# A change to a kernel

A Trainium2 kernel in raw Bass. Each change is traced through the code before it is run; then its result is given, and at the end why.

## The inputs

From the reference program:

~~~python
kernel_name = 'mk_decoder_preln_d1_seqx_r8_6cd3f8'
~~~

The reference program's inputs, by name, type and shape:

~~~text
x: float32 [8, 128, 256]
ctx_2048: float32 [8, 128, 256]
L0_attn_Wq: float32 [256, 256]
L0_attn_bq: float32 [256]
L0_attn_Wk: float32 [256, 64]
L0_attn_bk: float32 [64]
L0_attn_Wv: float32 [256, 64]
L0_attn_bv: float32 [64]
L0_attn_Wo: float32 [256, 256]
L0_attn_bo: float32 [256]
L0_ffn_gate_w: float32 [16, 256]
L0_ffn_sgate_w: float32 [1, 256]
L0_ffn_w13: float32 [16, 352, 256]
L0_ffn_w2: float32 [16, 256, 176]
L0_ffn_shared_gate_up_w: float32 [1408, 256]
L0_ffn_shared_down_w: float32 [256, 704]
~~~

## The kernel

This version passes the check below. Parts that the changes do not touch are left out, as marked.

~~~python
from contextlib import ExitStack
import numpy as np
import concourse.bass as bass
from concourse import mybir
F32 = mybir.dt.float32
F32R = mybir.dt.float32r
BF16 = mybir.dt.bfloat16
U32 = mybir.dt.uint32
U16 = mybir.dt.uint16
ALU = mybir.AluOpType
ACT = mybir.ActivationFunctionType
AX = mybir.AxisListType
B, T, D = 8, 128, 256
NH, DH, NG = 16, 16, 4
PAD = 32
BLK = 4
ROWT = 4
STK = 64
KC = D // 128
QKV = NH * DH + 2 * NG * DH
ROT = NH * DH + NG * DH
TOPK = 4
NE, HE, HS = 16, 176, 704
HID = NE * HE + HS
NC = -(-HID // 128)
RING = 4
PARTS = 3
NCO = NE + 1
HALF = 512
NHALF = B * T // HALF
HB = B // NHALF
WROW = KC * 256 + D
SCALE = DH ** -0.5
EPS = 1e-5
MASKED = -1e30
WARM = (11, 2, 10, 3)
def decoder_layer(nc, x_in, ctx_in, wqkv_in, bqkv_in, wo_in, bo_in, rope_in, masks_in, gate_in,
                  chunks_in, select_in, ident_in, iota_in, out):
    ctx = ExitStack()
    with ctx:
        def sb(name, shape, dt=F32):
            return ctx.enter_context(nc.sbuf_tensor(name, shape, dt))
        def bank(name, dt=F32):
            return ctx.enter_context(nc.psum_tensor(name, [128, 2048 // mybir.dt.size(dt)], dt))
        def sem(name):
            return ctx.enter_context(nc.semaphore(name))
        ident = sb("ident", [128, 128])
        ident_b = sb("ident_b", [128, 128], BF16)
        masks = sb("masks", [128, 2, BLK * 128], BF16)
        rope = sb("rope", [128, 2, ROT])
        wqkv = sb("wqkv", [128, KC, QKV])
        bqkv = sb("bqkv", [128, QKV])
# ... lines 53 to 57 left out
        iota = sb("iota", [128, NE])
        expo = sb("expo", [128, B])
        zero_b = sb("zero_b", [128, HALF], BF16)
        x = sb("x", [128, B + 2, D])
# ... lines 62 to 65 left out
        mv1 = sb("mv1", [128, B + 2, 2])
        ve1 = sb("ve1", [128, B])
        rstd1 = sb("rstd1", [128, B + 2])
        xth = sb("xth", [128, KC, B * T], F32R)
        xtl = sb("xtl", [128, KC, B * T], F32R)
        xn1 = sb("xn1", [128, D])
        xt1 = sb("xt1", [128, KC, 128])
        qkv = sb("qkv", [128, QKV])
        turned = sb("turned", [128, ROT])
        swapped = sb("swapped", [128, ROT])
        qk = sb("qk", [128, ROT])
        q_stk = sb("q_stk", [128, NH, STK], F32R)
        k_stk = sb("k_stk", [128, NG, STK], F32R)
        v_pad = sb("v_pad", [128, NG, PAD])
        qt = sb("qt", [128, 2, BLK, 128], F32R)
        kt = sb("kt", [128, 2, 128], F32R)
        xn2 = sb("xn2", [128, D])
        qc_stk = sb("qc_stk", [128, NH, STK], F32R)
        ctx_rows = sb("ctx_rows", [128, D])
        c_stk = sb("c_stk", [128, NH, STK], F32R)
        c_pad = sb("c_pad", [128, BLK, ROWT, PAD])
        qtc = sb("qtc", [128, 2, BLK, 128], F32R)
# ... lines 88 to 91 left out
        values_t = sb("values_t", [128, BLK, 128])
        inv = sb("inv", [128, NH])
        attn = sb("attn", [128, D])
        attn_t = sb("attn_t", [128, KC, 128])
        values_tc = sb("values_tc", [128, BLK, 128])
        inv_c = sb("inv_c", [128, NH])
        attn_c = sb("attn_c", [128, D])
        stat2 = sb("stat2", [128, 2, 6])
# ... lines 100 to 138 left out
        wqkv_loaded = sem("wqkv_loaded")
        rope_loaded = sem("rope_loaded")
        masks_loaded = sem("masks_loaded")
        wo_loaded = sem("wo_loaded")
# ... lines 143 to 148 left out
        stats1_ready = sem("stats1_ready")
        var1_ready = sem("var1_ready")
        rstd1_ready = sem("rstd1_ready")
        xb_ready = sem("xb_ready")
        chain1 = sem("chain1")
# ... lines 154 to 156 left out
        qkv_psum = sem("qkv_psum")
        qkv_ready = sem("qkv_ready")
        rope_step = sem("rope_step")
        v_ready = sem("v_ready")
        qk_ready = sem("qk_ready")
        qk_high = sem("qk_high")
        qk_low = sem("qk_low")
# ... lines 164 to 213 left out
        wl_ready = sem("wl_ready")
        up_psum = sem("up_psum")
        co_psum = sem("co_psum")
        silu_ready = sem("silu_ready")
        gu_ready = sem("gu_ready")
        hid_ready = sem("hid_ready")
        hidh_ready = sem("hidh_ready")
        hidl_ready = sem("hidl_ready")
        down_done = sem("down_done")
        yt_ready = sem("yt_ready")
        y_psum = sem("y_psum")
        y_ready = sem("y_ready")
        y_stored = sem("y_stored")
        block = ctx.enter_context(nc.Block())
        SELF, CROSS = 0, 1
        def store(sp, half, pair):
            m = 2 * half + pair
            sp.wait_ge(y_ready, m + 1)
            b = m * 2
            sp.dma_start(out[b:b + 2].rearrange("b p d -> p b d"), x3[:, b:b + 2, :]).then_inc(y_stored, 16)
        @block.sync
        def _(sp):
            sp.dma_start(x[:, 0:2, :], x_in[0:2].rearrange("b p d -> p b d")).then_inc(x_first, 16)
            sp.dma_start(wqkv[:, :, :], wqkv_in.rearrange("(k p) n -> p k n", p=128)).then_inc(wqkv_loaded, 16)
            sp.dma_start(rope[:, :, :], rope_in).then_inc(rope_loaded, 16)
            sp.dma_start(x[:, 2:B, :], x_in[2:B].rearrange("b p d -> p b d")).then_inc(x_rest, 16)
            sp.dma_start(ctx_sb[:, :, :], ctx_in.rearrange("b p d -> p b d")).then_inc(ctx_loaded, 16)
            sp.dma_start(gate[:, :, :], gate_in.rearrange("(k p) n -> p k n", p=128)).then_inc(gate_loaded, 16)
            sp.dma_start(iota[:, :], iota_in.partition_broadcast(128)).then_inc(gate_loaded, 16)
            def load_chunk(n, c, r):
                if not isinstance(n, int) or n >= RING:
                    sp.wait_ge(wl_ready, n - RING + 1)
                    sp.wait_ge(co_psum, n - RING + 1)
                sp.dma_start(w_raw[:, r, :], chunks_in[bass.ds(c, 1)].rearrange("c p n -> p (c n)")).then_inc(w_loaded[r], 16)
                sp.dma_start(sel[:, r, :].bitcast(U16), select_in[bass.ds(c, 1)].rearrange("c p n -> p (c n)")).then_inc(w_loaded[r], 16)
            for half in range(NHALF):
                for r in range(RING):
                    load_chunk(half * NC + r, r, r)
                with sp.Fori(1, NC // RING) as turn:
                    for r in range(RING):
                        load_chunk(turn * RING + (half * NC + r), turn * RING + r, r)
            for half in range(NHALF):
                for pair in range(2):
                    store(sp, half, pair)
            sp.wait_ge(y_stored, 16 * NHALF * 2)
        @block.gpsimd
        def _(pool):
            pool.memset(zero_b[:, :], 0.0).then_inc(zeros_ready, 1)
            pool.memset(q_stk[:, :, :].bitcast(F32), 0.0).then_inc(pads_ready, 1)
            pool.memset(k_stk[:, :, :].bitcast(F32), 0.0).then_inc(pads_ready, 1)
            pool.memset(v_pad[:, :, :], 1.0).then_inc(pads_ready, 1)
            pool.memset(expo[:, :], -0.5).then_inc(pads_ready, 1)
            pool.memset(rstd1[:, B:B + 2], 0.0).then_inc(pads_ready, 1)
            pool.memset(mv1[:, B:B + 2, :], 0.0).then_inc(pads_ready, 1)
            pool.memset(qc_stk[:, :, :].bitcast(F32), 0.0).then_inc(pads_ready, 1)
            pool.memset(c_stk[:, :, :].bitcast(F32), 0.0).then_inc(pads_ready, 1)
            pool.memset(c_pad[:, :, :, :], 1.0).then_inc(pads_ready, 1)
            pool.memset(x[:, B:B + 2, :], 0.0).then_inc(pads_ready, 1)
            pool.wait_ge(pads_ready, 10)
            pool.wait_ge(var1_ready, 1)
            pool.tensor_tensor(rstd1[:, 0:2], ve1[:, 0:2], expo[:, 0:2], ALU.pow).then_inc(rstd1_ready, 1)
            pool.wait_ge(ident_loaded, 16)
            pool.tensor_copy(ident_b[:, :], ident[:, :]).then_inc(ident_b_ready, 1)
            pool.wait_ge(var1_ready, 2)
            pool.tensor_tensor(rstd1[:, 2:B], ve1[:, 2:B], expo[:, 2:B], ALU.pow).then_inc(rstd1_ready, 1)
            pool.wait_ge(x_first, 16)
            pool.wait_ge(x_rest, 16)
            pool.wait_ge(wo_loaded, 32)
            for b in range(B):
                ins = pool.tensor_tensor(x2[:, b, :], x[:, b, :], bo[:, :], ALU.add)
            ins.then_inc(xb_ready, 1)
            pool.wait_ge(ctx_loaded, 16)
            def inverse_deviation(kind, b):
                pool.wait_ge(ve_ready[kind], b + 1)
                pool.tensor_tensor(rstd2[:, kind:kind + 1], ve2[:, kind:kind + 1], expo[:, 0:1], ALU.pow
                                   ).then_inc(rstd_ready[kind], 1)
            def pad_context(c):
                if not isinstance(c, int) or c:
                    pool.wait_ge(values_psum[CROSS], 2 * c)
                pool.tensor_copy(c_pad[:, :, :, 0:DH],
                                 ctx_sb[:, bass.ds(c, 1), :].rearrange("p b (j g d) -> p (b j) g d", j=BLK, g=ROWT)
                                 ).then_inc(c_pad_ready, 1)
            def stack_context(c):
                first = isinstance(c, int) and c == 0
                source = ctx_sb[:, bass.ds(c, 1), :]
                parts = c_stk[:, :, :].rearrange("p h (s d) -> p h s d", d=DH)
                if not first:
                    pool.wait_ge(ct_psum, 2 * c)
                    pool.wait_ge(ctx_low, c)
                pool.tensor_copy(parts[:, :, 0:3:2, :], source.rearrange("p b (h d) -> p (b h) d", h=NH)
                                 .unsqueeze(2).broadcast_to([128, NH, 2, DH])).then_inc(ctx_high, 1)
                pool.tensor_copy(ctx_rows[:, :], source.rearrange("p b d -> p (b d)")).then_inc(ctx_rows_ready, 1)
                pool.wait_ge(ctx_high, c + 1)
                pool.wait_ge(ctx_rows_ready, c + 1)
                pool.tensor_tensor(parts[:, :, 1, :], ctx_rows[:, :].rearrange("p (h d) -> p h d", h=NH),
                                   parts[:, :, 0, :].bitcast(F32), ALU.subtract).then_inc(ctx_low, 1)
            def iteration(t, cross_on, tail_on):
                if cross_on:
                    pad_context(t - 1)
                if tail_on:
                    inverse_deviation(CROSS, t - 2)
                stack_context(t)
                inverse_deviation(SELF, t)
            iteration(0, False, False)
            iteration(1, True, False)
            with pool.Fori(2, B) as t:
                iteration(t, True, True)
            pad_context(B - 1)
            inverse_deviation(CROSS, B - 2)
            def low_part(n, r):
                pool.wait_ge(wh_ready, n + 1)
                pool.tensor_tensor(w_l[:, r, :], w_raw[:, r, :], w_h[:, r, :].bitcast(F32), ALU.subtract
                                   ).then_inc(wl_ready, 1)
            low_part(0, 0)
            low_part(1, 1)
            inverse_deviation(CROSS, B - 1)
            low_part(2, 2)
            low_part(3, 3)
            with pool.Fori(RING, NHALF * NC, RING) as n:
                for r in range(RING):
                    low_part(n + r, r)
        @block.scalar
        def _(act):
            act.dma_start(ident[:, :], ident_in).then_inc(ident_loaded, 16)
            act.dma_start(bqkv[:, :], bqkv_in.partition_broadcast(128)).then_inc(rope_loaded, 16)
            act.dma_start(masks[:, :, :].bitcast(U16), masks_in).then_inc(masks_loaded, 16)
            act.dma_start(bo[:, :], bo_in.partition_broadcast(128)).then_inc(wo_loaded, 16)
            act.dma_start(wo[:, :, :], wo_in.rearrange("(k p) n -> p k n", p=128)).then_inc(wo_loaded, 16)
            def front_a(f):
                act.wait_ge(xt1_psum, f + 1)
                act.activation(xt1[:, :, :], ps_w[:, 0:KC * 128].rearrange("p (k n) -> p k n", k=KC), ACT.Copy
                               ).then_inc(xt1_ready, 1)
            def front_c(f, u):
                act.wait_ge(q_psum, 2 * f + u + 1)
                act.activation(qt[:, u, :, :], ps_q[:, :].rearrange("p (j n) -> p j n", j=BLK), ACT.Copy, scale=SCALE
                               ).then_inc(qt_ready, 1)
            def cross_q(c, u):
                act.wait_ge(qc_psum, 2 * c + u + 1)
                act.activation(qtc[:, u, :, :], ps_q[:, :].rearrange("p (j n) -> p j n", j=BLK), ACT.Copy, scale=SCALE
                               ).then_inc(qtc_ready, 1)
            def cross_k(c, u):
                act.wait_ge(ct_psum, 2 * c + u + 1)
                act.activation(ktc[:, u, :, :], ps_x[:, :].rearrange("p (j n) -> p j n", j=BLK), ACT.Copy
                               ).then_inc(ktc_ready, 1)
            def exps(kind, b, u):
                for g in (2 * u, 2 * u + 1):
                    act.wait_ge(max_ready[kind], 4 * b + g + 1)
                    for j in range(BLK):
                        ins = act.activation(probs[:, g, j, :], ps_s[g][:, 128 * j:128 * j + 128], ACT.Exp,
                                             bias=neg_max[:, g, j:j + 1])
                    ins.then_inc(probs_ready[kind], 1)
            def take_probs_t(kind, b, g):
                act.wait_ge(probs_t_psum[kind], 4 * b + g + 1)
                act.activation(probs_t[:, g, :, :], ps_s[g].rearrange("p (j n) -> p j n", j=BLK), ACT.Copy
                               ).then_inc(probs_t_ready[kind][g // 2], 1)
            def take_values(kind, b):
                act.wait_ge(values_psum[kind], 2 * b + 2)
                act.activation((values_t if kind == SELF else values_tc)[:, :, :],
                               ps_o[:, :].rearrange("p (j n) -> p j n", j=BLK), ACT.Copy).then_inc(values_taken[kind], 1)
            def take_attn_t(b):
                act.wait_ge(attn_t_psum, b + 1)
                act.activation(attn_t[:, :, :], ps_x[:, 0:KC * 128].rearrange("p (k n) -> p k n", k=KC), ACT.Copy
                               ).then_inc(attn_t_ready, 1)
            def take_xth(b, source):
                act.wait_ge(xt3_psum, b + 1)
                act.activation(xth[:, :, bass.ds(b * T, T)],
                               source[:, 0:KC * 128].rearrange("p (k n) -> p k n", k=KC), ACT.Copy
                               ).then_inc(xth_ready, 1)
            def take_logits_t(half):
                act.wait_ge(lt_psum, half + 1)
                act.activation(logits_t[:, half * HALF:(half + 1) * HALF], ps_w[0:NCO + 1, :], ACT.Copy
                               ).then_inc(lt_ready, 1)
            def route_exps(half):
                bs = slice(half * HB, (half + 1) * HB)
                act.wait_ge(shifted_ready, half + 1)
                act.activation(ex[:, bs, :], ex[:, bs, :], ACT.Exp).then_inc(exps_ready, 1)
                act.activation(ex_g[:, bs], logits[:, bs, NE], ACT.Exp, scale=-1.0).then_inc(exps_ready, 1)
            def take_coefs(half):
                act.wait_ge(coef_psum, half + 1)
                act.activation(coef_t[:, half * HALF:(half + 1) * HALF], ps_w[0:PARTS * NCO, :].bitcast(BF16)[:, 0:HALF],
                               ACT.Copy).then_inc(coef_t_ready, 1)
            def iteration(t, cross_on, tail_on):
                if tail_on:
                    take_values(CROSS, t - 2)
                exps(SELF, t, 0)
                front_a(t + 1)
                if cross_on:
                    cross_k(t - 1, 0)
                    cross_q(t - 1, 0)
                exps(SELF, t, 1)
                if cross_on:
                    cross_k(t - 1, 1)
                    cross_q(t - 1, 1)
                take_probs_t(SELF, t, 2)
                take_values(SELF, t)
                if tail_on:
                    take_xth(t - 2, ps_x)
                if cross_on:
                    exps(CROSS, t - 1, 0)
                    exps(CROSS, t - 1, 1)
                take_attn_t(t)
                front_c(t + 1, 0)
                if cross_on:
                    take_probs_t(CROSS, t - 1, 2)
                front_c(t + 1, 1)
# ... lines 419 to 425 left out
            def high_part(n, r, m):
                act.wait_ge(w_loaded[r], 32 * (m + 1))
                if not isinstance(n, int) or n >= RING:
                    act.wait_ge(down_done, n - RING + 1)
                act.activation(w_h[:, r, :], w_raw[:, r, :], ACT.Copy).then_inc(wh_ready, 1)
# ... lines 431 to 443 left out
            take_values(CROSS, B - 1)
            take_coefs(0)
            def chunk(n, k, q, ahead=True):
                if ahead:
                    r = (k + 2) % RING
                    high_part(n + 2, r, q + (k + 2) // RING)
                act.wait_ge(up_psum, 2 * n + 1)
                if not isinstance(n, int) or n >= 2:
                    act.wait_ge(gu_ready, n - 1)
                act.activation(silu[:, k % 2, :], ps_g[k % 2][:, :], ACT.Silu).then_inc(silu_ready, 1)
                act.wait_ge(hid_ready, n + 1)
                if not isinstance(n, int) or n >= 2:
                    act.wait_ge(down_done, n - 1)
                act.activation(hid_h[:, k % 2, :], hid[:, k % 2, :], ACT.Copy).then_inc(hidh_ready, 1)
            turns = NC // RING
            for half in range(NHALF):
                if half == 0:
                    for k in range(RING):
                        chunk(k, k, 0)
                        if k == 0:
                            take_xth(B - 1, ps_w)
                        if k == 1:
                            take_logits_t(1)
                        if k == 2:
                            route_exps(1)
                    first = 1
                else:
                    first = 0
                with act.Fori(first, turns - 1) as i:
                    q = half * turns + i
                    for k in range(RING):
                        chunk(q * RING + k, k, q)
                q = half * turns + turns - 1
                for k in range(RING):
                    chunk(q * RING + k, k, q, ahead=half == 0 or k < RING - 2)
                    if half == 0 and k == 2:
                        take_coefs(1)
                act.wait_ge(down_done, (half + 1) * NC)
                act.activation(y_t[:, 0, :], ps_y[0][:, :], ACT.Copy).then_inc(yt_ready, 1)
        @block.vector
        def _(dve):
            def one(ap, i):
                return ap[:, bass.ds(i, 1), :].rearrange("p b d -> p (b d)")
            links = [0]
            def link(ins):
                links[0] += 1
                ins.then_inc(chain1, 1)
                dve.wait_ge(chain1, links[0])
            def first_norms(bs):
                done = bs.start
                for b in range(bs.start, bs.stop):
                    dve.bn_stats(stat1[:, b, :], x[:, b, :]).then_inc(stats1_ready, 1)
                for b in range(bs.start, bs.stop):
                    dve.wait_ge(stats1_ready, done + b + 1)
                    dve.bn_aggr(mv1[:, b, :], stat1[:, b, :]).then_inc(stats1_ready, 1)
                dve.wait_ge(stats1_ready, 2 * bs.stop)
                dve.tensor_scalar(ve1[:, bs], mv1[:, bs, 1], EPS, None, ALU.add).then_inc(var1_ready, 1)
            def front_n(f):
                dve.wait_ge(xt1_psum, f)
                dve.tensor_scalar(xn1[:, :], one(x, f), mv1[:, bass.ds(f, 1), 0], rstd1[:, bass.ds(f, 1)], ALU.subtract, ALU.mult).then_inc(xn1_ready, 1)
            def front_r(f):
                dve.wait_ge(qkv_psum, f + 1)
                dve.tensor_tensor(qkv[:, :], ps_w[:, 0:QKV], bqkv[:, :], ALU.add).then_inc(qkv_ready, 1)
                dve.wait_ge(qkv_ready, f + 1)
                halves = qkv[:, 0:ROT].rearrange("p (h s i) -> p h s i", s=2, i=DH // 2)
                sines = rope[:, 1, :].rearrange("p (h s i) -> p h s i", s=2, i=DH // 2)
                turn = swapped[:, :].rearrange("p (h s i) -> p h s i", s=2, i=DH // 2)
                dve.tensor_tensor(turned[:, :], qkv[:, 0:ROT], rope[:, 0, :], ALU.mult).then_inc(rope_step, 1)
                dve.tensor_tensor(turn[:, :, 0, :], halves[:, :, 1, :], sines[:, :, 0, :], ALU.mult).then_inc(rope_step, 1)
                dve.tensor_tensor(turn[:, :, 1, :], halves[:, :, 0, :], sines[:, :, 1, :], ALU.mult).then_inc(rope_step, 1)
            def front_p(f):
                nq = NH * DH
                dve.wait_ge(rope_step, 3 * (f + 1))
                dve.tensor_tensor(qk[:, :], turned[:, :], swapped[:, :], ALU.add).then_inc(qk_ready, 1)
                queries = qk[:, 0:nq].rearrange("p (h d) -> p h d", h=NH)
                keys = qk[:, nq:ROT].rearrange("p (h d) -> p h d", h=NG)
                q_parts = q_stk[:, :, :].rearrange("p h (s d) -> p h s d", d=DH)
                k_parts = k_stk[:, :, :].rearrange("p h (s d) -> p h s d", d=DH)
                dve.wait_ge(qk_ready, f + 1)
                dve.tensor_copy(q_parts[:, :, 0:2, :], queries.unsqueeze(2).broadcast_to([128, NH, 2, DH])
                                ).then_inc(qk_high, 1)
                dve.tensor_copy(k_parts[:, :, 0:3:2, :], keys.unsqueeze(2).broadcast_to([128, NG, 2, DH])
                                ).then_inc(qk_high, 1)
                dve.wait_ge(qk_high, 2 * f + 2)
                dve.tensor_tensor(q_parts[:, :, 2, :], queries, q_parts[:, :, 0, :].bitcast(F32), ALU.subtract
                                  ).then_inc(qk_low, 1)
                dve.tensor_tensor(k_parts[:, :, 1, :], keys, k_parts[:, :, 0, :].bitcast(F32), ALU.subtract
                                  ).then_inc(qk_low, 1)
            def front_v(f):
                if not isinstance(f, int) or f:
                    dve.wait_ge(values_psum[SELF], 2 * f)
                dve.tensor_copy(v_pad[:, :, 0:DH], qkv[:, ROT:QKV].rearrange("p (g d) -> p g d", g=NG)
                                ).then_inc(v_ready, 1)
            def front_k(f):
                dve.wait_ge(k_psum, f + 1)
                dve.tensor_copy(kt[:, :, :], ps_w[:, 0:256].rearrange("p (u n) -> p u n", u=2)).then_inc(kt_ready, 1)
            def row_max(kind, b, u):
                for g in (2 * u, 2 * u + 1):
                    dve.wait_ge(scores_psum[kind], 4 * b + g + 1)
                    dve.tensor_reduce(neg_max[:, g, :], ps_s[g].rearrange("p (j n) -> p j n", j=BLK), AX.X, ALU.max,
                                      negate=True).then_inc(max_ready[kind], 1)
            def take_probs_t(kind, b, g):
                dve.wait_ge(probs_t_psum[kind], 4 * b + g + 1)
                dve.tensor_copy(probs_t[:, g, :, :], ps_s[g].rearrange("p (j n) -> p j n", j=BLK)
                                ).then_inc(probs_t_ready[kind][g // 2], 1)
            def normalise(kind, b, inverse, result):
                dve.wait_ge(rows_psum[kind], b + 1)
                heads = ps_o[:, :].rearrange("p (h c) -> p h c", h=NH)
                dve.reciprocal(inverse[:, :], heads[:, :, DH]).then_inc(inv_ready[kind], 1)
                dve.wait_ge(inv_ready[kind], b + 1)
                if kind == SELF:
                    heads = heads.rearrange("p (j g) c -> p j g c", j=BLK)
                    dve.tensor_tensor(result[:, :].rearrange("p (g j d) -> p j g d", g=NG, j=BLK), heads[:, :, :, 0:DH],
                                      inverse[:, :].rearrange("p (j g) -> p j g", j=BLK).unsqueeze(3).broadcast_to([128, BLK, NG, DH]),
                                      ALU.mult).then_inc(attn_ready[kind], 1)
                else:
                    dve.tensor_tensor(result[:, :].rearrange("p (h d) -> p h d", h=NH), heads[:, :, 0:DH],
                                      inverse[:, :].unsqueeze(2).broadcast_to([128, NH, DH]), ALU.mult
                                      ).then_inc(attn_ready[kind], 1)
            def carry_wait(i):
                dve.memset(spare[:, i:i + 1], 0.0)
            def statistics(kind, b):
                rows, rows_ready = ((x2, x2_ready), (x3, x3_ready))[kind]
                dve.wait_ge(rows_ready, b + 1)
                carry_wait(2 * kind)
                dve.bn_stats(stat2[:, kind, :], one(rows, b)).then_inc(stat_ready[kind], 1)
                dve.wait_ge(stat_ready[kind], b + 1)
                carry_wait(2 * kind + 1)
                dve.bn_aggr(mv2[:, kind, :], stat2[:, kind, :]).then_inc(mv_ready[kind], 1)
                dve.wait_ge(mv_ready[kind], b + 1)
                dve.tensor_scalar(ve2[:, kind:kind + 1], mv2[:, kind, 1:2], EPS, None, ALU.add
                                  ).then_inc(ve_ready[kind], 1)
            def cross_rows(b):
                normalise(CROSS, b, inv_c, attn_c)
                dve.wait_ge(attn_ready[CROSS], b + 1)
                dve.tensor_tensor(one(x3, b), attn_c[:, :], one(x2, b), ALU.add).then_inc(x3_ready, 1)
            def third_norm(b):
                dve.wait_ge(rstd_ready[CROSS], b + 1)
                dve.tensor_scalar(xn3[:, :], one(x3, b), mv2[:, CROSS, 0:1], rstd2[:, CROSS:CROSS + 1],
                                  ALU.subtract, ALU.mult).then_inc(xn3_ready, 1)
            def second_norm(b):
                dve.wait_ge(rstd_ready[SELF], b + 1)
                dve.tensor_scalar(xn2[:, :], one(x2, b), mv2[:, SELF, 0:1], rstd2[:, SELF:SELF + 1],
                                  ALU.subtract, ALU.mult).then_inc(xn2_ready, 1)
            def stack_queries(b):
                queries = xn2[:, :].rearrange("p (h d) -> p h d", h=NH)
                parts = qc_stk[:, :, :].rearrange("p h (s d) -> p h s d", d=DH)
                dve.wait_ge(xn2_ready, b + 1)
                dve.tensor_copy(parts[:, :, 0:2, :], queries.unsqueeze(2).broadcast_to([128, NH, 2, DH])
                                ).then_inc(xn2_high, 1)
                dve.wait_ge(xn2_high, b + 1)
                dve.tensor_tensor(parts[:, :, 2, :], queries, parts[:, :, 0, :].bitcast(F32), ALU.subtract
                                  ).then_inc(xn2_low, 1)
            def take_xtl(b, source):
                dve.wait_ge(xth_ready, b + 1)
                cols = bass.ds(b * T, T)
                dve.tensor_tensor(xtl[:, :, cols], source[:, 0:KC * 128].rearrange("p (k n) -> p k n", k=KC),
                                  xth[:, :, cols].bitcast(F32), ALU.subtract).then_inc(xtl_ready, 1)
            def iteration(t, cross_on, tail_on):
                if cross_on:
                    second_norm(t - 1)
                row_max(SELF, t, 0)
                if cross_on:
                    stack_queries(t - 1)
                row_max(SELF, t, 1)
                if tail_on:
                    cross_rows(t - 2)
                if not cross_on:
                    dve.wait_ge(x_rest, 16)
                    first_norms(slice(2, B))
                if tail_on:
                    statistics(CROSS, t - 2)
                take_probs_t(SELF, t, 0)
                take_probs_t(SELF, t, 1)
                if tail_on:
                    third_norm(t - 2)
                front_r(t + 1)
                take_probs_t(SELF, t, 3)
                if cross_on:
                    row_max(CROSS, t - 1, 0)
                front_p(t + 1)
                if tail_on:
                    take_xtl(t - 2, ps_x)
                if cross_on:
                    row_max(CROSS, t - 1, 1)
                normalise(SELF, t, inv, attn)
                if cross_on:
                    take_probs_t(CROSS, t - 1, 0)
                front_k(t + 1)
                if cross_on:
                    take_probs_t(CROSS, t - 1, 1)
                front_v(t + 1)
                if cross_on:
                    take_probs_t(CROSS, t - 1, 3)
                dve.wait_ge(wo_psum, t + 1)
                if isinstance(t, int):
                    dve.wait_ge(xb_ready, 1)
                dve.tensor_tensor(one(x2, t), ps_w[:, 0:D], one(x2, t), ALU.add).then_inc(x2_ready, 1)
                statistics(SELF, t)
                if isinstance(t, int):
                    dve.wait_ge(rstd1_ready, 2)
                front_n(t + 2)
            dve.wait_ge(x_first, 16)
            dve.wait_ge(pads_ready, 10)
            first_norms(slice(0, 2))
            dve.wait_ge(rstd1_ready, 1)
            front_n(0)
            dve.wait_ge(rope_loaded, 32)
            front_r(0)
            front_p(0)
            front_v(0)
            front_k(0)
            front_n(1)
            iteration(0, False, False)
            dve.wait_ge(gate_loaded, 32)
            dve.tensor_copy(gate_h[:, :, :], gate[:, :, :]).then_inc(gate_h_ready, 1)
            dve.wait_ge(gate_h_ready, 1)
            dve.tensor_tensor(gate_l[:, :, :], gate[:, :, :], gate_h[:, :, :].bitcast(F32), ALU.subtract
                              ).then_inc(gate_l_ready, 1)
            iteration(1, True, False)
            with dve.Fori(2, B) as t:
                iteration(t, True, True)
            def over(ap, n):
                return ap.unsqueeze(2).broadcast_to([128, HB, n])
            def route_shift(half):
                bs = slice(half * HB, (half + 1) * HB)
                dve.wait_ge(logits_psum, half + 1)
                link(dve.tensor_copy(logits[:, bs, :],
                                     ps_w[:, 0:HB * (NCO + 1)].rearrange("p (b e) -> p b e", b=HB)[:, :, 0:NCO]))
                link(dve.tensor_reduce(top_l[:, bs], logits[:, bs, 0:NE], AX.X, ALU.max))
                dve.tensor_tensor(ex[:, bs, :], logits[:, bs, 0:NE], over(top_l[:, bs], NE), ALU.subtract
                                  ).then_inc(shifted_ready, 1)
            def route_top(half):
                bs = slice(half * HB, (half + 1) * HB)
                dve.wait_ge(exps_ready, 2 * half + 2)
                dve.tensor_scalar(ex_g1[:, bs], ex_g[:, bs], 1.0, None, ALU.add).then_inc(chain1, 1)
                dve.tensor_reduce(ex_sum[:, bs], ex[:, bs, :], AX.X, ALU.add).then_inc(chain1, 1)
                links[0] += 2
                for b in range(bs.start, bs.stop):
                    dve.max(top_v[:, b, :], ex[:, b, :]).then_inc(route, 1)
                for b in range(bs.start, bs.stop):
                    dve.wait_ge(route, 2 * bs.start + b - bs.start + 1)
                    dve.max_index(top_i[:, b, :], top_v[:, b, :], ex[:, b, :]).then_inc(route, 1)
                dve.wait_ge(chain1, links[0])
                dve.reciprocal(ex_inv[:, bs], ex_sum[:, bs]).then_inc(chain1, 1)
                dve.reciprocal(coef[:, bs, NE], ex_g1[:, bs]).then_inc(chain1, 1)
                links[0] += 2
                dve.wait_ge(route, 2 * bs.stop)
                link(dve.tensor_copy(top_f[:, bs, :], top_i[:, bs, :]))
            def route_pick(half):
                bs = slice(half * HB, (half + 1) * HB)
                for k in range(TOPK):
                    dve.tensor_tensor(picked[:, k, bs, :], iota[:, :].unsqueeze(1).broadcast_to([128, HB, NE]),
                                      over(top_f[:, bs, k], NE), ALU.is_equal).then_inc(chain1, 1)
                    links[0] += 1
                dve.wait_ge(chain1, links[0])
                for k in range(TOPK):
                    dve.tensor_tensor(picked[:, k, bs, :], picked[:, k, bs, :], over(top_v[:, bs, k], NE), ALU.mult
                                      ).then_inc(chain1, 1)
                    links[0] += 1
                dve.wait_ge(chain1, links[0])
            def route_sum(half):
                bs = slice(half * HB, (half + 1) * HB)
                link(dve.tensor_tensor(picked[:, 0:2, bs, :], picked[:, 0:2, bs, :], picked[:, 2:4, bs, :], ALU.add))
                link(dve.tensor_tensor(picked[:, 0, bs, :], picked[:, 0, bs, :], picked[:, 1, bs, :], ALU.add))
                link(dve.tensor_tensor(coef[:, bs, 0:NE], picked[:, 0, bs, :], over(ex_inv[:, bs], NE), ALU.mult))
            def route_parts(half):
                bs = slice(half * HB, (half + 1) * HB)
                link(dve.tensor_copy(coef_b[:, bs, 0, :], coef[:, bs, :]))
                link(dve.tensor_tensor(coef_r[:, 0, bs, :], coef[:, bs, :], coef_b[:, bs, 0, :], ALU.subtract))
                link(dve.tensor_copy(coef_b[:, bs, 1, :], coef_r[:, 0, bs, :]))
                link(dve.tensor_tensor(coef_r[:, 1, bs, :], coef_r[:, 0, bs, :], coef_b[:, bs, 1, :], ALU.subtract))
                dve.tensor_copy(coef_b[:, bs, 2, :], coef_r[:, 1, bs, :]).then_inc(coef_ready, 1)
            second_norm(B - 1)
# ... lines 718 to 734 left out
            def chunk(n, k):
                dve.wait_ge(silu_ready, n + 1)
                dve.wait_ge(up_psum, 2 * n + 2)
                dve.tensor_tensor(gu[:, k % 2, :], silu[:, k % 2, :], ps_u[k % 2][:, :], ALU.mult).then_inc(gu_ready, 1)
                dve.wait_ge(gu_ready, n + 1)
                dve.wait_ge(co_psum, n + 1)
                if not isinstance(n, int) or n >= 2:
                    dve.wait_ge(hidl_ready, n - 1)
                dve.tensor_tensor(hid[:, k % 2, :], gu[:, k % 2, :], ps_c[:, :], ALU.mult).then_inc(hid_ready, 1)
                dve.wait_ge(hidh_ready, n + 1)
                dve.tensor_tensor(hid_l[:, k % 2, :], hid[:, k % 2, :], hid_h[:, k % 2, :].bitcast(F32), ALU.subtract
                                  ).then_inc(hidl_ready, 1)
            def finish(half):
                dve.wait_ge(down_done, (half + 1) * NC)
                dve.tensor_copy(y_t[:, 1, :], ps_y[1][:, :]).then_inc(yt_ready, 1)
            def sum_rows(half, pair):
                m = 2 * half + pair
                dve.wait_ge(y_psum, m + 1)
                dve.tensor_tensor(x3[:, 2 * m:2 * m + 2, :], ps_t[:, :].rearrange("p (b d) -> p b d", b=2),
                                  x3[:, 2 * m:2 * m + 2, :], ALU.add).then_inc(y_ready, 1)
# ... lines 755 to 778 left out
        def _(pe):
            def front_a(f):
                pe.wait_ge(xn1_ready, f + 1)
                if not isinstance(f, int) or f >= 2:
                    pe.wait_ge(x2_ready, f - 1)
                for k in range(KC):
                    ins = pe.transpose(ps_w[:, 128 * k:128 * k + 128], xn1[:, 128 * k:128 * k + 128], ident[:, :])
                ins.then_inc(xt1_psum, 1)
            def front_b(f):
                pe.wait_ge(xt1_ready, f + 1)
                for k in range(KC):
                    ins = pe.matmul(ps_w[:, 0:QKV], xt1[:, k, :], wqkv[:, k, :], start=k == 0, stop=k == KC - 1)
                ins.then_inc(qkv_psum, 1)
            def stacked(parts, first):
                return parts[:, first:first + 2, :].rearrange("p h s -> p (h s)").bitcast(F32)
            def front_c(f, u):
                pe.wait_ge(qk_low, 2 * f + 2)
                if u:
                    pe.wait_ge(qt_ready, 2 * f + 1)
                elif not isinstance(f, int) or f >= 2:
                    pe.wait_ge(qtc_ready, 2 * (f - 1))
                for j in range(BLK):
                    first = 2 * BLK * u + 2 * j
                    ins = pe.transpose(ps_q[:, 128 * j:128 * j + 128], stacked(q_stk, first), ident[:, :])
                ins.then_inc(q_psum, 1)
                if u == 0:
                    for v in range(2):
                        ins = pe.transpose(ps_w[:, 128 * v:128 * v + 128], stacked(k_stk, 2 * v), ident[:, :])
                    ins.then_inc(k_psum, 1)
            def scores(kind, b, u):
                queries = qt if kind == SELF else qtc
                for g in (2 * u, 2 * u + 1):
                    pe.matmul(ps_s[g], ident_b[:, :], masks[:, kind, :], start=True, stop=False)
                for j in range(BLK):
                    for g in (2 * u, 2 * u + 1):
                        rows = slice(STK * (g % 2), STK * (g % 2) + STK)
                        keys = kt[rows, u, :] if kind == SELF else ktc[rows, u, j, :]
                        ins = pe.matmul(ps_s[g][:, 128 * j:128 * j + 128], queries[rows, u, j, :], keys,
                                        start=False, stop=j == BLK - 1)
                        if j == BLK - 1:
                            ins.then_inc(scores_psum[kind], 1)
            def transpose_probs(kind, b, u):
                for g in (2 * u, 2 * u + 1):
                    pe.wait_ge(probs_ready[kind], 4 * b + g + 1)
                    for j in range(BLK):
                        ins = pe.transpose(ps_s[g][:, 128 * j:128 * j + 128], probs[:, g, j, :], ident[:, :])
                    ins.then_inc(probs_t_psum[kind], 1)
# ... lines 826 to 838 left out
            def turn_values(kind, b):
                pe.wait_ge(values_taken[kind], b + 1)
                for j in range(BLK):
                    ins = pe.transpose(ps_o[:, 128 * j:128 * j + 128], (values_t if kind == SELF else values_tc)[:, j, :],
                                       ident[:, :])
                ins.then_inc(rows_psum[kind], 1)
            def turn_attn(b):
                pe.wait_ge(attn_ready[SELF], b + 1)
                for k in range(KC):
                    ins = pe.transpose(ps_x[:, 128 * k:128 * k + 128], attn[:, 128 * k:128 * k + 128], ident[:, :])
                ins.then_inc(attn_t_psum, 1)
            def project(b):
                pe.wait_ge(attn_t_ready, b + 1)
                pe.wait_ge(kt_ready, b + 2)
                for k in range(KC):
                    ins = pe.matmul(ps_w[:, 0:D], attn_t[:, k, :], wo[:, k, :], start=k == 0, stop=k == KC - 1)
                ins.then_inc(wo_psum, 1)
            def cross_keys(c, u):
                pe.wait_ge(ctx_high, c + 1)
                pe.wait_ge(ctx_low, c + 1)
                if u:
                    pe.wait_ge(ktc_ready, 2 * c + 1)
                else:
                    pe.wait_ge(attn_t_ready, c + 1)
                for j in range(BLK):
                    first = BLK * j + 2 * u
                    ins = pe.transpose(ps_x[:, 128 * j:128 * j + 128], stacked(c_stk, first), ident[:, :])
                ins.then_inc(ct_psum, 1)
            def cross_queries(c, u):
                pe.wait_ge(xn2_low, c + 1)
                if u:
                    pe.wait_ge(qtc_ready, 2 * c + 1)
                else:
                    pe.wait_ge(qt_ready, 2 * (c + 2))
                for j in range(BLK):
                    first = BLK * j + 2 * u
                    ins = pe.transpose(ps_q[:, 128 * j:128 * j + 128], stacked(qc_stk, first), ident[:, :])
                ins.then_inc(qc_psum, 1)
            def third_norm(b, target):
                pe.wait_ge(xn3_ready, b + 1)
                for k in range(KC):
                    ins = pe.transpose(target[:, 128 * k:128 * k + 128], xn3[:, 128 * k:128 * k + 128], ident[:, :])
                ins.then_inc(xt3_psum, 1)
            def iteration(t, cross_on, tail_on):
                c = t - 1
                pe.wait_ge(qt_ready, 2 * t + 1)
                pe.wait_ge(kt_ready, t + 1)
                scores(SELF, t, 0)
                if tail_on:
                    turn_values(CROSS, t - 2)
                pe.wait_ge(qt_ready, 2 * t + 2)
                scores(SELF, t, 1)
                front_a(t + 1)
                if cross_on:
                    cross_keys(c, 0)
                    cross_queries(c, 0)
                transpose_probs(SELF, t, 0)
                front_b(t + 1)
                if cross_on:
                    cross_keys(c, 1)
                    cross_queries(c, 1)
                transpose_probs(SELF, t, 1)
                if cross_on:
                    pe.wait_ge(qtc_ready, 2 * t - 1)
                    pe.wait_ge(ktc_ready, 2 * t - 1)
                    pe.wait_ge(probs_t_ready[SELF][0], 2 * t + 2)
                    scores(CROSS, c, 0)
                if tail_on:
                    pe.wait_ge(attn_ready[CROSS], t - 1)
                values(SELF, t, 0)
                values(SELF, t, 1)
                if cross_on:
                    pe.wait_ge(qtc_ready, 2 * t)
                    pe.wait_ge(ktc_ready, 2 * t)
                if tail_on:
                    third_norm(t - 2, ps_x)
                if cross_on:
                    scores(CROSS, c, 1)
                turn_values(SELF, t)
                if cross_on:
                    transpose_probs(CROSS, c, 0)
                front_c(t + 1, 0)
                if tail_on:
                    pe.wait_ge(xtl_ready, t - 1)
                turn_attn(t)
                if cross_on:
                    transpose_probs(CROSS, c, 1)
                project(t)
                front_c(t + 1, 1)
                if cross_on:
                    values(CROSS, c, 0)
                    values(CROSS, c, 1)
            def three(outs, pairs_h, pairs_l, first, last):
                n = len(pairs_h)
                todo = [(pairs_h[k][0], pairs_h[k][1]) for k in range(n)]
                todo += [(pairs_h[k][0], pairs_l[k][1]) for k in range(n)]
                todo += [(pairs_l[k][0], pairs_h[k][1]) for k in range(n)]
                for i, (w, m) in enumerate(todo):
                    ins = pe.matmul(outs, w, m, start=first and i == 0, stop=last and i == len(todo) - 1,
                                    skip_group_check=not (first and last))
                return ins
            def route_logits(half):
                pe.wait_ge(gate_l_ready, 1)
                pe.wait_ge(xtl_ready, (half + 1) * HB)
                cols = slice(half * HALF, (half + 1) * HALF)
                three(ps_w[0:NCO + 1, :],
                      [(gate_h[:, k, :], xth[:, k, cols]) for k in range(KC)],
                      [(gate_l[:, k, :], xtl[:, k, cols]) for k in range(KC)], True, True).then_inc(lt_psum, 1)
            def turn_logits(half):
                pe.wait_ge(lt_ready, half + 1)
                for i in range(HB):
                    b = half * HB + i
                    ins = pe.transpose(ps_w[:, (NCO + 1) * i:(NCO + 1) * (i + 1)], logits_t[:, T * b:T * b + T],
                                       ident[0:NCO + 1, 0:NCO + 1])
                ins.then_inc(logits_psum, 1)
            def turn_coefs(half):
                pe.wait_ge(coef_ready, half + 1)
                for i in range(HB):
                    ins = pe.transpose(ps_w[0:PARTS * NCO, :].bitcast(BF16)[:, T * i:T * i + T],
                                       coef_b[:, half * HB + i, :, :].rearrange("p s e -> p (s e)"), ident_b[:, :])
                ins.then_inc(coef_psum, 1)
            def keep_clock(n):
                for _ in range(n):
                    pe.matmul(ps_s[0], zero_b[:, 0:128], zero_b[:, :], start=True, stop=True)
# ... lines 963 to 999 left out
            def rows_of(n, k, half, early=False):
                cols = slice(half * HALF, (half + 1) * HALF)
                pe.wait_ge(wl_ready, n + 1)
                for part in range(2):
                    if not early:
                        pe.wait_ge([silu_ready, gu_ready][part], n - 1)
                    weights = [slice(256 * c + 128 * part, 256 * c + 128 * part + 128) for c in range(KC)]
                    three([ps_g, ps_u][part][k % 2][:, :],
                          [(w_h[:, k, weights[c]], xth[:, c, cols]) for c in range(KC)],
                          [(w_l[:, k, weights[c]], xtl[:, c, cols]) for c in range(KC)], True, True).then_inc(up_psum, 1)
            def coefs_of(n, k, half):
                if not isinstance(n, int) or n:
                    pe.wait_ge(hid_ready, n)
                pe.matmul(ps_c[:, :], sel[:, k, :], coef_t[:, half * HALF:(half + 1) * HALF], start=True, stop=True
                          ).then_inc(co_psum, 1)
            def up(n, k, half):
                rows_of(n, k, half)
                coefs_of(n, k, half)
            def down(n, k, last=False):
                pe.wait_ge(hidl_ready, n + 1)
                for m in range(KC):
                    rows = slice(KC * 256 + 128 * m, KC * 256 + 128 * m + 128)
                    ins = three(ps_y[m][:, :], [(w_h[:, k, rows], hid_h[:, k % 2, :])],
                                [(w_l[:, k, rows], hid_l[:, k % 2, :])], False, last)
                ins.then_inc(down_done, 1)
            def open_rows():
                for m in range(KC):
                    pe.matmul(ps_y[m][:, :], zero_b[0:1, 0:128], zero_b[0:1, :], start=True, stop=False,
                              skip_group_check=True)
# ... lines 1029 to 1087 left out
def bf16_bits(table):
    return (table.astype(np.float32).view(np.uint32) >> 16).astype(np.uint16)
def lay_out(inputs):
    a = {k: np.asarray(v) for k, v in inputs.items()}
    f = np.float32
    got = {"x_in": a["x"], "ctx_in": a["ctx_2048"]}
    heads = np.arange(NH).reshape(2, 2, BLK).transpose(0, 2, 1).reshape(-1)
    columns = (heads[:, None] * DH + np.arange(DH)).reshape(-1)
    got["wqkv_in"] = np.concatenate([a["L0_attn_Wq"][:, columns], a["L0_attn_Wk"], a["L0_attn_Wv"]], axis=1)
    got["bqkv_in"] = np.concatenate([a["L0_attn_bq"][columns], a["L0_attn_bk"], a["L0_attn_bv"]])
    got["wo_in"] = a["L0_attn_Wo"]
    got["bo_in"] = a["L0_attn_bo"]
    half = DH // 2
    freq = (1.0 / f(10000.0) ** (np.arange(half, dtype=f) * f(2.0) / f(DH))).astype(f)
    angle = (np.arange(T, dtype=f)[:, None] * freq[None, :]).astype(f)
    cos, sin = np.cos(angle).astype(f), np.sin(angle).astype(f)
    heads = ROT // DH
    got["rope_in"] = np.stack([np.tile(np.concatenate([cos, cos], 1), (1, heads)),
                               np.tile(np.concatenate([-sin, sin], 1), (1, heads))], axis=1).astype(f)
    i, j = np.arange(T)[:, None], np.arange(T)[None, :]
    seen = [(i >= j) & ((j >= i - 64) | (j < 4)), i >= j]
    got["masks_in"] = np.stack([np.tile(np.where(s, 0.0, MASKED), (1, BLK)) for s in seen], axis=1)
# ... lines 1110 to 1121 left out
    got["select_in"] = bf16_bits(np.tile(one, (1, PARTS, 1)))
    got["ident_in"] = np.eye(128, dtype=f)
    got["iota_in"] = np.arange(NE, dtype=f)
    return {k: np.ascontiguousarray(v) for k, v in got.items()}
def kernel(**inputs):
    import concourse.bacc as bacc
    from concourse.bass_utils import run_bass_kernel_spmd
    arrays = lay_out(inputs)
    nc = bacc.Bacc("TRN2", target_bir_lowering=False, num_devices=1)
    args = {k: nc.dram_tensor(f"{k}_dram", v.shape, mybir.dt.from_np(v.dtype), kind="ExternalInput").ap()
            for k, v in arrays.items()}
    out = nc.dram_tensor("out_dram", (B, T, D), F32, kind="ExternalOutput").ap()
    decoder_layer(nc, out=out, **args)
    r = run_bass_kernel_spmd(nc, [{f"{k}_dram": v for k, v in arrays.items()}], core_ids=[0])
    return r.results[0]["out_dram"]
~~~

## The check

Each version is built for the chip and then run in the instruction-level simulator with its race detector on. The run must end, and the outputs must be finite and agree with the reference within bounds. A version can fail by a data race, a semaphore race, a deadlock, NaN or inf, wrong values, a read of memory that it has not written, or a refusal by the build. The simulator fills memory that was never written with NaN and refuses most reads of bytes that still belong to an earlier tile. The race detector takes semaphore waits and drains, with what follows from them, as order. Queue order serves between TensorE's matmuls and transposes, except in the row-tile case below; on another engine it does not order a compute instruction's write after an earlier compute instruction's read, whatever the distance. It also counts as data races, when nothing orders them, two engines on one PSUM bank and 32-partition quadrant, reads included; two matmuls from different row tiles of one tiling mode into one bank and quadrant; and two Pool instructions in which different Q7 cores both read or both write the same 16 partitions, the cores being counted from each operand's start partition. A wait on an engine's compute instruction covers its earlier compute instructions. Most reads of SBUF or PSUM bytes last written under another tensor's name are refused, padding included.

## Change 1, to the kernel above

~~~diff
--- before.py
+++ after.py
@@ -274,14 +274,26 @@
             pool.tensor_tensor(rstd1[:, 0:2], ve1[:, 0:2], expo[:, 0:2], ALU.pow).then_inc(rstd1_ready, 1)
             pool.wait_ge(ident_loaded, 16)
             pool.tensor_copy(ident_b[:, :], ident[:, :]).then_inc(ident_b_ready, 1)
-            pool.wait_ge(var1_ready, 2)
-            pool.tensor_tensor(rstd1[:, 2:B], ve1[:, 2:B], expo[:, 2:B], ALU.pow).then_inc(rstd1_ready, 1)
+            def turn(f):
+                if not isinstance(f, int) or f:
+                    pool.wait_ge(qk_ready, f)
+                pool.wait_ge(qkv_ready, f + 1)
+                halves = qkv[:, 0:ROT].rearrange("p (h s i) -> p h s i", s=2, i=DH // 2)
+                sines = rope[:, 1, :].rearrange("p (h s i) -> p h s i", s=2, i=DH // 2)
+                other = swapped[:, :].rearrange("p (h s i) -> p h s i", s=2, i=DH // 2)
+                pool.tensor_tensor(turned[:, :], qkv[:, 0:ROT], rope[:, 0, :], ALU.mult).then_inc(rope_step, 1)
+                pool.tensor_tensor(other[:, :, 0, :], halves[:, :, 1, :], sines[:, :, 0, :], ALU.mult).then_inc(rope_step, 1)
+                pool.tensor_tensor(other[:, :, 1, :], halves[:, :, 0, :], sines[:, :, 1, :], ALU.mult).then_inc(rope_step, 1)
+            pool.wait_ge(rope_loaded, 32)
+            turn(0)
             pool.wait_ge(x_first, 16)
             pool.wait_ge(x_rest, 16)
             pool.wait_ge(wo_loaded, 32)
             for b in range(B):
                 ins = pool.tensor_tensor(x2[:, b, :], x[:, b, :], bo[:, :], ALU.add)
             ins.then_inc(xb_ready, 1)
+            pool.wait_ge(var1_ready, 2)
+            pool.tensor_tensor(rstd1[:, 2:B], ve1[:, 2:B], expo[:, 2:B], ALU.pow).then_inc(rstd1_ready, 1)
             pool.wait_ge(ctx_loaded, 16)
             def inverse_deviation(kind, b):
                 pool.wait_ge(ve_ready[kind], b + 1)
@@ -312,6 +324,7 @@
                     pad_context(t - 1)
                 if tail_on:
                     inverse_deviation(CROSS, t - 2)
+                turn(t + 1)
                 stack_context(t)
                 inverse_deviation(SELF, t)
             iteration(0, False, False)
@@ -504,26 +517,22 @@
             def front_r(f):
                 dve.wait_ge(qkv_psum, f + 1)
                 dve.tensor_tensor(qkv[:, :], ps_w[:, 0:QKV], bqkv[:, :], ALU.add).then_inc(qkv_ready, 1)
-                dve.wait_ge(qkv_ready, f + 1)
-                halves = qkv[:, 0:ROT].rearrange("p (h s i) -> p h s i", s=2, i=DH // 2)
-                sines = rope[:, 1, :].rearrange("p (h s i) -> p h s i", s=2, i=DH // 2)
-                turn = swapped[:, :].rearrange("p (h s i) -> p h s i", s=2, i=DH // 2)
-                dve.tensor_tensor(turned[:, :], qkv[:, 0:ROT], rope[:, 0, :], ALU.mult).then_inc(rope_step, 1)
-                dve.tensor_tensor(turn[:, :, 0, :], halves[:, :, 1, :], sines[:, :, 0, :], ALU.mult).then_inc(rope_step, 1)
-                dve.tensor_tensor(turn[:, :, 1, :], halves[:, :, 0, :], sines[:, :, 1, :], ALU.mult).then_inc(rope_step, 1)
+            def stacks():
+                nq = NH * DH
+                return (qk[:, 0:nq].rearrange("p (h d) -> p h d", h=NH), qk[:, nq:ROT].rearrange("p (h d) -> p h d", h=NG),
+                        q_stk[:, :, :].rearrange("p h (s d) -> p h s d", d=DH),
+                        k_stk[:, :, :].rearrange("p h (s d) -> p h s d", d=DH))
             def front_p(f):
-                nq = NH * DH
                 dve.wait_ge(rope_step, 3 * (f + 1))
                 dve.tensor_tensor(qk[:, :], turned[:, :], swapped[:, :], ALU.add).then_inc(qk_ready, 1)
-                queries = qk[:, 0:nq].rearrange("p (h d) -> p h d", h=NH)
-                keys = qk[:, nq:ROT].rearrange("p (h d) -> p h d", h=NG)
-                q_parts = q_stk[:, :, :].rearrange("p h (s d) -> p h s d", d=DH)
-                k_parts = k_stk[:, :, :].rearrange("p h (s d) -> p h s d", d=DH)
+                queries, keys, q_parts, k_parts = stacks()
                 dve.wait_ge(qk_ready, f + 1)
                 dve.tensor_copy(q_parts[:, :, 0:2, :], queries.unsqueeze(2).broadcast_to([128, NH, 2, DH])
                                 ).then_inc(qk_high, 1)
                 dve.tensor_copy(k_parts[:, :, 0:3:2, :], keys.unsqueeze(2).broadcast_to([128, NG, 2, DH])
                                 ).then_inc(qk_high, 1)
+            def front_l(f):
+                queries, keys, q_parts, k_parts = stacks()
                 dve.wait_ge(qk_high, 2 * f + 2)
                 dve.tensor_tensor(q_parts[:, :, 2, :], queries, q_parts[:, :, 0, :].bitcast(F32), ALU.subtract
                                   ).then_inc(qk_low, 1)
@@ -621,11 +630,12 @@
                 take_probs_t(SELF, t, 3)
                 if cross_on:
                     row_max(CROSS, t - 1, 0)
-                front_p(t + 1)
                 if tail_on:
                     take_xtl(t - 2, ps_x)
+                front_p(t + 1)
                 if cross_on:
                     row_max(CROSS, t - 1, 1)
+                front_l(t + 1)
                 normalise(SELF, t, inv, attn)
                 if cross_on:
                     take_probs_t(CROSS, t - 1, 0)
@@ -651,6 +661,7 @@
             dve.wait_ge(rope_loaded, 32)
             front_r(0)
             front_p(0)
+            front_l(0)
             front_v(0)
             front_k(0)
             front_n(1)
~~~

### Trace

**Step 1. The hunks in order.**
- Pool preamble: the `rstd1[:, 2:B]` power and its `var1_ready` 2 wait move behind the `x2` additions. `turn(f)` is new. It reads `qkv` and `rope`, writes `turned` and `swapped`, waits on `qk_ready`, `qkv_ready` and `rope_loaded`, and increments `rope_step`.
- Pool `iteration`: `turn(t + 1)` goes between `inverse_deviation(CROSS, t - 2)` and `stack_context(t)`.
- DVE `front_r`: the three products and the wait on `qkv_ready` leave.
- DVE `front_p`/`front_l`: the low parts of `q_stk`/`k_stk` become `front_l`; `stacks()` supplies the views.
- DVE `iteration`: `take_xtl` now precedes `front_p`; `front_l(t + 1)` follows `row_max(CROSS, t - 1, 1)`.
- DVE preamble: `front_l(0)` is added.

**Step 2. Are the new Pool operands legal and written?** `turned`, `swapped`, `qkv` and `rope` are SBUF F32. The Trainium skill's PSUM page says GpSimd cannot access PSUM; no operand here is in PSUM. Views are [128, 320] for `turned`, and [128, 20, 8] twice for `swapped`. ROT is 256 + 64 = 320 and 20·16 = 320, so the two half writes cover `swapped`. `rope` is loaded by SP, `bqkv` by Act, 16 each on `rope_loaded`; Pool's wait for 32 needs both. `qkv` is written by `front_r` and waited for through `qkv_ready` f + 1. All operands start at partition 0, so each Q7 core keeps its own 16 partitions. The local name `other` avoids hiding the function `turn`. Closed.

**Step 3. Can `turn(f)` overwrite data still being read?** Pool waits `pool.wait_ge(qk_ready, f)`. `qk_ready` reaches f when the addition of `front_p(f - 1)`, the only reader of `turned` and `swapped`, has finished. For f = 0 there is no reader. For f = 1 the wait is for 1, for f = 8 for 8. The earlier Pool writes are ordered too, since that addition waited for `rope_step` 3f.

**Step 4. Can DVE overwrite `qkv` while Pool reads it?** `front_r(f + 1)` writes `qkv`. Before it on DVE stands `front_p(f)` with `dve.wait_ge(rope_step, 3 * (f + 1))`. Only Pool increments `rope_step`, three per turn, and `turn(f + 1)` cannot start before `qk_ready` f + 1, which follows that very wait. So 3(f + 1) means all three products of `turn(f)` and no others. f = 0: 3; f = 4: 15; f = 8: 27. There is no ambiguous increment here.

**Step 5. What did the removed `dve.wait_ge(qkv_ready, f + 1)` also protect?**
- `front_v(f)` reads `qkv[:, ROT:QKV]` on DVE. The Trainium skill warns that the Vector engine's DRAIN does not make a same-engine read after write safe, so a semaphore must order it. Pool waits for `qkv_ready` f + 1 before the products, and DVE waits for `rope_step` before `front_v`; the order follows through Pool.
- Between `front_r` and `front_p` now stand `take_probs_t(SELF, t, 3)`, `row_max(CROSS, t - 1, 0)` and `take_xtl(t - 2, ps_x)`. None reads `qkv`. The `neg_max` rows 0 and 1 were last written by `row_max(SELF, t, 0)`. The cross scores follow PE's wait on `probs_t_ready[SELF][0]`, whose DVE increments come later than that write. `take_xtl` waits for `xth_ready` and writes fresh columns of `xtl`.
- The `qkv` read of `front_v(f)` against the next `front_r`: `front_n` later on DVE leads via `xn1_ready`, PE and Act to `qkv_psum`. For f = 0 it is `front_n(1)`, then `front_a(1)`, `front_b(1)`, `qkv_psum` 2. That chain is untouched.

**Step 6. Does splitting `front_l` leave `qk` or the stacks open?** `front_l(f)` starts with `qk_high` 2f + 2, so it reads finished high parts. `qk` itself was waited for in `front_p`. The next write of `qk`, in `front_p(f + 1)`, must follow the reads in `front_l(f)`: those raise `qk_low` to 2f + 2, PE `front_c(f, 0)` waits for it, and DVE `front_k(f)` waits for `k_psum` f + 1. `front_k` comes after `front_l` both in the preamble and in `iteration`. PE's reads of `q_stk` in `front_c(f, 1)` end before the next iteration's `front_b`, which DVE awaits through `qkv_psum` before `front_p(f + 1)`. `row_max` between the halves touches only `neg_max` and `ps_s`.

**Step 7. Can the preamble deadlock?** `rstd1[:, 0:2]` and `ident_b` are made before `turn(0)`, so DVE gets `front_n(0)` and `front_r(0)`, giving `qkv_ready` 1; `turn(0)` gives `rope_step` 3. Pool then adds `x2` and waits for `var1_ready` 2, which comes from `first_norms(slice(2, B))` in DVE iteration 0, ahead of any wait for `rstd1_ready` 2 or `xb_ready`. Does that `first_norms` need something Pool has yet to make? It stands behind the two self `row_max` calls, which need masks, `ident_b` and `front_c(0)`, all available. PE's opening lines are left out and are unchanged.

**Step 8. Can the loops deadlock?** Trip 0: `turn(1)` needs `qk_ready` 1 and `qkv_ready` 2, from `front_r(1)`; that needs nothing from Pool trip 0. `front_p(1)` gets `rope_step` 6. Then `stack_context(0)` and `inverse_deviation(SELF, 0)` serve trip 1.
Trip 1: `pad_context(0)` does not wait. `turn(2)` needs `qkv_ready` 3. PE's path to `front_b(2)` uses `cross_keys(0, 0)`, fed by `stack_context(0)` in trip 0, and `cross_queries(0, 0)`, fed by `second_norm(0)`.
Trip 4: `pad_context(3)` waits for `values_psum[CROSS]` 6, made by the end of PE trip 3. `inverse_deviation(CROSS, 2)` waits for `ve_ready` 3, made by `statistics(CROSS, 2)` before `front_r(5)`; DVE's `third_norm(2)` needs exactly that Pool result, which precedes `turn(5)`. `stack_context(4)` waits for `ct_psum` 8, from `cross_keys(3, u)`, fed by Pool trip 3.
Last trip, t = 7: `turn(8)` waits for `qk_ready` 8 and `qkv_ready` 9, and `front_r(8)` exists. Turns and `front_p` calls both run 0 to 8.

**Step 9. Does the earlier `take_xtl` close a cycle?** It needs Act's `take_xth(t - 2, ps_x)`, hence PE's `third_norm(t - 2, ps_x)`. Before that PE needs self probabilities 0, 1 and 3 from DVE, already issued, part 2 from Act, and earlier cross operands. PE's `front_c(t + 1, 0)`, which needs `qk_low`, comes afterwards. `row_max(CROSS, t - 1, 1)` before `front_l` needs `scores(CROSS, c, 1)`, also ahead of `front_c(t + 1, 0)`. `ps_x` is not rewritten until `turn_attn`, behind `xtl_ready` t - 1. `normalise(SELF, t)` needs `turn_values`, likewise ahead. No cycle.

**Step 10. Moved `rstd1` power and values.** `ve1[:, 2:B]` is complete at `var1_ready` 2, and `front_n(2)` is behind `rstd1_ready` 2. The products are the same three fp32 multiplications with the same operands, so the rotation is unchanged.

**Step 11. Weighing.** The riskiest new access is Pool's read of `qkv` against `front_r(f + 1)`; `dve.wait_ge(rope_step, 3 * (f + 1))` closes it, and `pool.wait_ge(qk_ready, f)` closes the reverse one on `turned` and `swapped`. No fault was found, so the forecast is that this version passes.

Verdict before the run: it passes the check (chance of passing: 92 in 100).

### Result

The version passed the check.

## Why change 1 passed

A near version deadlocked:

~~~text
DeadlockException: Deadlock detected!
simulate(): machine quiescent with 42 timeline(s) still parked — deadlock:
  core 0 I-1717: parked on SemWait { wait: SyncWait { sync_type: semaphore, id: 128, ant_name: Some("qk_low"), wait_mode: sem_ge_imm, wait_value: Some(2), wait_reg: None }, receive_overhead_ns: 29 }
  core 0 I-251: parked on SemWait { wait: SyncWait { sync_type: semaphore, id: 115, ant_name: Some("var1_ready"), wait_mode: sem_ge_imm, wait_value: Some(2), wait_reg: None }, receive_overhead_ns: 35 }
[cut]
~~~

From that version to this one (the hunks that bear on the fault; 4 others are left out):

~~~diff
--- before.py
+++ after.py
@@ -275,6 +275,4 @@
             pool.wait_ge(ident_loaded, 16)
             pool.tensor_copy(ident_b[:, :], ident[:, :]).then_inc(ident_b_ready, 1)
-            pool.wait_ge(var1_ready, 2)
-            pool.tensor_tensor(rstd1[:, 2:B], ve1[:, 2:B], expo[:, 2:B], ALU.pow).then_inc(rstd1_ready, 1)
             def turn(f):
                 if not isinstance(f, int) or f:
@@ -295,4 +293,6 @@
                 ins = pool.tensor_tensor(x2[:, b, :], x[:, b, :], bo[:, :], ALU.add)
             ins.then_inc(xb_ready, 1)
+            pool.wait_ge(var1_ready, 2)
+            pool.tensor_tensor(rstd1[:, 2:B], ve1[:, 2:B], expo[:, 2:B], ALU.pow).then_inc(rstd1_ready, 1)
             pool.wait_ge(ctx_loaded, 16)
             def inverse_deviation(kind, b):
~~~

The easiest place to break is Pool's order before its first `turn`. `front_p(0)` on DVE waits with `dve.wait_ge(rope_step, 3 * (f + 1))` for 3, which only `turn(0)` supplies. `var1_ready` 2 comes from `first_norms(slice(2, B))` in `iteration(0, False, False)`, behind `front_p(0)` on DVE. Pool therefore must not wait for `var1_ready` 2 before `turn(0)`. Here `pool.wait_ge(var1_ready, 2)` stands after `turn(0)` and the `x2` additions, so the order runs forward.

The near version kept that wait ahead of `turn(0)`. Its message shows I-251 parked on `var1_ready` with `wait_value: Some(2)`, which is that Pool wait. I-1717, parked on `qk_low` 2, is likely PE's `pe.wait_ge(qk_low, 2 * f + 2)` at f = 0. DVE's own wait on `rope_step` is not in the printed part. It is the kernel's code that closes the cycle. In the kernel before change 1 the wait in the early place was harmless, because DVE itself made the products of `front_r(0)` and `rope_step` did not depend on Pool.

The later buffers are safe by handshake: `pool.wait_ge(qk_ready, f)` guards `turned` and `swapped`, and the `rope_step` wait guards `qkv`. The deciding rule comes from the code: an engine's queue waits in order, so a wait must not stand before the work its setter needs.

On a chip. No chip run of this version is shown, and a pass in the simulator leaves that open.

The trace in hindsight. Step 7 decided it: it placed `turn(0)` before the wait for `var1_ready` 2 and put the setter in DVE iteration 0, ahead of any wait for `rstd1_ready` 2 or `xb_ready`. The near version's message confirms that this order carries the case. One detail of step 1 is false: `pool.wait_ge(rope_loaded, 32)` stands once ahead of `turn(0)` and is not a wait inside `turn(f)`; nothing later rests on it. Step 7 rests on PE's left-out opening lines, and steps 8 and 9 on `values`, whose definition is left out; the pass settles for the simulator that neither closes a cycle. Steps 3 to 6 on the shared buffers are also borne out by the race detector's silence.

To carry over. When work moves to another engine, check each wait already standing ahead of it on that queue: does its setter come, on the setter's own queue, after a wait for the moved work?
